# Reordering of the kernel's opening: input loads, first attention norm, router columns and rotary tables

A Trainium2 kernel in Tile, reviewed for correctness before it was run.

## The reference

~~~python
import numpy as np
import jax
import jax.numpy as jnp
def _softmax(x, axis=-1):
    return jax.nn.softmax(x, axis=axis)
def _gelu(x):
    return jax.nn.gelu(x, approximate=True)
def _silu(x):
    return jax.nn.silu(x)
def _sigmoid(x):
    return jax.nn.sigmoid(x)
def _layernorm(x, axis=-1, eps=1e-05):
    m = jnp.mean(x, axis=axis, keepdims=True)
    v = jnp.var(x, axis=axis, keepdims=True)
    return (x - m) / jnp.sqrt(v + eps)
def _scatter_add(tgt, idx, src, axis=0):
    return tgt.at[idx].add(src)
def _segment_sum(src, seg, n):
    return jax.ops.segment_sum(src, seg, n)
kernel_name = 'mk_seq_preln_d1_jaxref_r8_f1b352'
def setup_inputs(seed: int=0):
    np.random.seed(seed)
    _w = jnp.asarray
    def _L0_attn_setup():
        import jax, jax.numpy as jnp
        import numpy as np
        import math
        S = 128
        EPS = 1e-05
        def _rope_seq(x):
            B, L, two, s = x.shape
            half = s // 2
            pos = jnp.arange(L, dtype=jnp.float32)[:, None]
            inv_freq = 10000.0 ** (jnp.arange(half, dtype=jnp.float32) / half)
            sinusoid = pos[..., None] * inv_freq[None, None, :]
            sin = jnp.sin(sinusoid)
            cos = jnp.cos(sinusoid)
            x1, x2 = jnp.split(x, 2, axis=-1)
            return jnp.concatenate([x1 * cos - x2 * sin, x2 * cos + x1 * sin], axis=-1)
        key = jax.random.key(seed)
        ks = jax.random.split(key, 8)
        B, L, D = (8, 128, 128)
        E = 2 * D
        x = jax.random.normal(ks[0], (B, L, D), dtype=jnp.float32)
        g = jnp.ones((1,), dtype=jnp.float32)
        uv_w = jax.random.normal(ks[1], (2 * E + S, D), dtype=jnp.float32) * 0.02
        gamma = jax.random.uniform(ks[2], (2, S), dtype=jnp.float32)
        beta = jax.random.uniform(ks[3], (2, S), dtype=jnp.float32)
        w_rel = jax.random.uniform(ks[4], (2 * L - 1,), dtype=jnp.float32)
        o_w = jax.random.normal(ks[5], (D, E), dtype=jnp.float32) * 0.02
        res_scale = jnp.ones((D,), dtype=jnp.float32)
        return {'x': x, 'g': g, 'uv_w': uv_w, 'gamma': gamma, 'beta': beta, 'w_rel': w_rel, 'o_w': o_w, 'res_scale': res_scale}
    _L0_attn_in = _L0_attn_setup()
    def _L0_ffn_setup():
        import jax, jax.numpy as jnp
        import numpy as np
        B, S, H, F, E, K = (4, 512, 128, 512, 8, 2)
        LN_EPS = 1e-05
        key = jax.random.key(seed)
        kx, kr, k1, k2 = jax.random.split(key, 4)
        x = jax.random.normal(kx, (B, S, H), dtype=jnp.float32)
        gamma = jnp.ones((H,), jnp.float32)
        beta = jnp.zeros((H,), jnp.float32)
        Wr = jax.random.normal(kr, (H, E), jnp.float32) * 0.02
        br = jnp.zeros((E,), jnp.float32)
        W1 = jax.random.normal(k1, (E, H, F), jnp.float32) * (1.0 / np.sqrt(H))
        b1 = jnp.zeros((E, F), jnp.float32)
        W2 = jax.random.normal(k2, (E, F, H), jnp.float32) * (1.0 / np.sqrt(F))
        b2 = jnp.zeros((E, H), jnp.float32)
        return {'x': x, 'gamma': gamma, 'beta': beta, 'Wr': Wr, 'br': br, 'W1': W1, 'b1': b1, 'W2': W2, 'b2': b2}
    _L0_ffn_in = _L0_ffn_setup()
    _d = {'L0_attn_x': _L0_attn_in['x'], 'L0_attn_g': _L0_attn_in['g'], 'L0_attn_uv_w': _L0_attn_in['uv_w'], 'L0_attn_gamma': _L0_attn_in['gamma'], 'L0_attn_beta': _L0_attn_in['beta'], 'L0_attn_w_rel': _L0_attn_in['w_rel'], 'L0_attn_o_w': _L0_attn_in['o_w'], 'L0_attn_res_scale': _L0_attn_in['res_scale'], 'L0_ffn_gamma': _L0_ffn_in['gamma'], 'L0_ffn_beta': _L0_ffn_in['beta'], 'L0_ffn_Wr': _L0_ffn_in['Wr'], 'L0_ffn_br': _L0_ffn_in['br'], 'L0_ffn_W1': _L0_ffn_in['W1'], 'L0_ffn_b1': _L0_ffn_in['b1'], 'L0_ffn_W2': _L0_ffn_in['W2'], 'L0_ffn_b2': _L0_ffn_in['b2']}
    _x0 = _d['L0_attn_x']
    _d['L0_attn_x'] = jax.random.normal(jax.random.fold_in(jax.random.key(seed), 1), (8, 512, 128), dtype=_x0.dtype)
    del _x0
    return _d
def reference(L0_attn_x, L0_attn_g, L0_attn_uv_w, L0_attn_gamma, L0_attn_beta, L0_attn_w_rel, L0_attn_o_w, L0_attn_res_scale, L0_ffn_gamma, L0_ffn_beta, L0_ffn_Wr, L0_ffn_br, L0_ffn_W1, L0_ffn_b1, L0_ffn_W2, L0_ffn_b2):
    def _L0_attn_ref(x, g, uv_w, gamma, beta, w_rel, o_w, res_scale):
        import jax, jax.numpy as jnp
        import numpy as np
        import math
        S = 128
        EPS = 1e-05
        def _rope_seq(x):
            B, L, two, s = x.shape
            half = s // 2
            pos = jnp.arange(L, dtype=jnp.float32)[:, None]
            inv_freq = 10000.0 ** (jnp.arange(half, dtype=jnp.float32) / half)
            sinusoid = pos[..., None] * inv_freq[None, None, :]
            sin = jnp.sin(sinusoid)
            cos = jnp.cos(sinusoid)
            x1, x2 = jnp.split(x, 2, axis=-1)
            return jnp.concatenate([x1 * cos - x2 * sin, x2 * cos + x1 * sin], axis=-1)
        B, L, D = x.shape
        E = (uv_w.shape[0] - S) // 2
        sqrt_s = math.sqrt(S)
        norm = jnp.linalg.norm(x, axis=-1, keepdims=True) * D ** (-0.5)
        xn = x / jnp.maximum(norm, EPS) * g
        uv = jax.nn.silu(xn @ uv_w.T)
        u = uv[..., :E]
        v = uv[..., E:2 * E]
        base = uv[..., 2 * E:]
        base = base[:, :, None, :] * gamma[None, None] + beta
        base = _rope_seq(base)
        q = base[:, :, 0]
        k = base[:, :, 1]
        qk = jnp.einsum('bis,bjs->bij', q, k)
        idx = jnp.arange(L)[None, :] - jnp.arange(L)[:, None] + (L - 1)
        qk = qk + w_rel[idx][None]
        kernel = jnp.square(jax.nn.relu(qk / sqrt_s))
        out = u * jnp.einsum('bij,bje->bie', kernel, v)
        out = out @ o_w.T
        return x * res_scale + out
    def _L0_ffn_ref(x, gamma, beta, Wr, br, W1, b1, W2, b2):
        import jax, jax.numpy as jnp
        import numpy as np
        B, S, H, F, E, K = (4, 512, 128, 512, 8, 2)
        LN_EPS = 1e-05
        residual = x
        mu = jnp.mean(x, axis=-1, keepdims=True)
        var = jnp.var(x, axis=-1, keepdims=True)
        xn = (x - mu) * jax.lax.rsqrt(var + LN_EPS) * gamma + beta
        probs = jax.nn.softmax(xn @ Wr + br, axis=-1)
        scores, idx = jax.lax.top_k(probs, K)
        def expert_fn(w):
            W1_e, b1_e, W2_e, b2_e = w
            return jax.nn.relu(xn @ W1_e + b1_e) @ W2_e + b2_e
        full = jax.lax.map(expert_fn, (W1, b1, W2, b2))
        full = jnp.moveaxis(full, 0, 2)
        c = jnp.einsum('ef,efh->eh', jax.nn.relu(b1), W2) + b2
        c_total = c.sum(axis=0)
        sel_full = jnp.take_along_axis(full, idx[..., None], axis=2)
        c_sel = c[idx]
        output = jnp.sum(scores[..., None] * (sel_full - c_sel + c_total), axis=2)
        return residual + output
    x = L0_attn_x
    x = x + _L0_attn_ref(_layernorm(x, axis=-1), L0_attn_g, L0_attn_uv_w, L0_attn_gamma, L0_attn_beta, L0_attn_w_rel, L0_attn_o_w, L0_attn_res_scale)
    x = x + _L0_ffn_ref(_layernorm(x, axis=-1), L0_ffn_gamma, L0_ffn_beta, L0_ffn_Wr, L0_ffn_br, L0_ffn_W1, L0_ffn_b1, L0_ffn_W2, L0_ffn_b2)
    return x
_drawn_inputs = setup_inputs
def setup_inputs(seed=0):
    import zlib
    import numpy as np
    out = dict(_drawn_inputs(seed))
    spreads = {'L0_attn_res_scale': (1.0, 0.2),
     'L0_ffn_gamma': (1.0, 0.2),
     'L0_ffn_beta': (0.0, 0.1),
     'L0_ffn_br': (0.0, 0.1),
     'L0_ffn_b1': (0.0, 0.1),
     'L0_ffn_b2': (0.0, 0.1)}
    factors = {}
    for name, (base, spread) in spreads.items():
        noise = np.random.default_rng([zlib.crc32(name.encode()), seed]).standard_normal(out[name].shape)
        drawn = base * np.exp(spread * noise) if base else spread * noise
        out[name] = jnp.asarray(drawn.astype(out[name].dtype))
    for name, factor in factors.items():
        out[name] = (out[name] * factor).astype(out[name].dtype)
    return out
~~~

## The kernel before

This version passed the check below.

Parts that the change does not touch are left out, as marked.

~~~python
import math
from contextlib import ExitStack
from functools import partial
import numpy as np
import concourse.bass as bass
import concourse.tile as tile
from concourse import mybir
from concourse._compat import with_exitstack
from concourse.masks import make_identity
F32 = mybir.dt.float32
BF16 = mybir.dt.bfloat16
I32 = mybir.dt.int32
AF = mybir.ActivationFunctionType
ALU = mybir.AluOpType
AX = mybir.AxisListType
PSUM = bass.MemoryType.PSUM
ENG = mybir.EngineType
P = 128
T = 256
PLANS = (2, 6)
def _blocks(B, L):
    return 2 ** int(math.log2(B * L // T) + 1)
def _slots(B, L, NE):
    whole = 2 * B * L // T - _planned(PLANS[1] - 1, L, NE)
    order = []
    for i in range(whole):
        order.append((2, i))
        if i < NE - 1:
            order.append((1, i))
    return order
def _planned(b, L, NE):
# ... lines 32 to 73 left out
):
    nc = tc.nc
    B, L, D = x.shape
    E = owT.shape[0]
    NE = wr.shape[1]
    F = (we.shape[2] * P) // (2 * P + 1)
    NFC = F // P
    NT = L // P
    NEC = E // P
    BW = 2 * L - P
    EPS = 1e-5
    N = B * L
    J = T // P
    BLOCKS = _blocks(B, L)
    SH = int(math.log2(T))
    PAY = D + 1
    DR = D + NE
    const = ctx.enter_context(tc.tile_pool(name="const", bufs=1))
    io = ctx.enter_context(tc.tile_pool(name="io", bufs=3))
    work = ctx.enter_context(tc.tile_pool(name="work", bufs=2))
    small = ctx.enter_context(tc.tile_pool(name="small", bufs=3))
    dram = ctx.enter_context(
        tc.tile_pool(name="dram", bufs=1, space=bass.MemoryType.DRAM)
    )
    ps = ctx.enter_context(tc.tile_pool(name="ps", bufs=4, space=PSUM))
    ps_h = ctx.enter_context(tc.tile_pool(name="ps_h", bufs=2, space=PSUM))
    ps_f = ctx.enter_context(tc.tile_pool(name="ps_f", bufs=2, space=PSUM))
    runs = [[], [(None, None)]]
    def pool(ins, group=None):
        if group is None or group != runs[1][-1][0]:
            runs[0], runs[1] = runs[1], []
        for _, other in runs[0]:
            if other is None:
                continue
            tc.add_manual_dep(
                ins.ins,
                other.name,
                mybir.DependencyInfo(
                    mybir.DependencyClass.NoSync, mybir.DependencyReason.DATA
                ),
                reason="order",
            )
        runs[1].append((group, ins.ins))
        return ins
    def ordered(ins, after):
        for other in after:
            tc.add_manual_dep(
                ins,
                other.name,
                mybir.DependencyInfo(
                    mybir.DependencyClass.Sync, mybir.DependencyReason.DATA
                ),
                reason="all of the rows",
            )
    side = []
    def drip(n):
        while n > 0 and side:
            if next(side[0], side) is side:
                side.pop(0)
            else:
                n -= 1
    def drip_all():
        drip(1 << 30)
    waiting = {"rows": [], "ys": []}
    def scatter(group):
        i = waiting[group].pop(0)()
        return i
    def pace(ins):
        for group in ("rows", "ys"):
            if waiting[group]:
                ordered(scatter(group), [ins.ins])
                return
    def scatter_all(group, leave=0):
        while len(waiting[group]) > leave:
            scatter(group)
    grouped = {"rows": [], "ys": []}
    def apart(ins, group, after=(), beside=()):
        if grouped[group]:
            tc.declare_no_dep(
                ins, group=group, keep=[*after, *beside], reason="other rows"
            )
        tc.add_to_no_dep_group(group, ins)
        grouped[group].append(ins)
        ordered(ins, after)
    x1_all = const.tile([P, B * NT, DR], F32, name="x1_all")
    def load_x(b):
        t = x1_all[:, b * NT : (b + 1) * NT, :D]
        nc.sync.dma_start(t, x[b].rearrange("(c p) d -> p c d", p=P))
        return t
    nc.scalar.preload_act_table(AF.Silu)
    xs = [load_x(0)]
    BASE = 2 * E + 2 * NE
    uv_sb = const.tile([D, BASE + P], F32, name="uv_sb")
    nc.sync.dma_start(uv_sb[:, BASE:], uvT[:, 2 * E :])
    cos_sb = work.tile([P, L], F32, tag="sc", name="cos_sb")
    nc.sync.dma_start(cos_sb, cosT)
    sin_sb = work.tile([P, L], F32, tag="sc", name="sin_sb")
    nc.sync.dma_start(sin_sb, sinT)
    gb_sb = const.tile([P, 8], F32, name="gb_sb")
    nc.scalar.dma_start(gb_sb, gbcols)
    g_sb = const.tile([P, 1], F32, name="g_sb")
    nc.scalar.dma_start(g_sb, g.to_broadcast([P, 1]))
    wr_sb = const.tile([D, NE], F32, name="wr_sb")
    nc.scalar.dma_start(wr_sb, wr)
    fgb_sb = const.tile([P, 3], F32, name="fgb_sb")
    nc.scalar.dma_start(fgb_sb, fgb)
    xs.append(load_x(1))
    nc.sync.dma_start(uv_sb[:, : 2 * E], uvT[:, : 2 * E])
    bias_sb = const.tile([P, BW], F32, name="bias_sb")
    nc.sync.dma_start(bias_sb, rel)
    rs_sb = const.tile([P, D], F32, name="rs_sb")
    nc.sync.dma_start(rs_sb, res_scale.to_broadcast([P, D]))
    for b in range(2, B):
        xs.append(load_x(b))
    rb1 = const.tile([P, NE, NFC], F32, name="rb1")
    nc.sync.dma_start(rb1, b1T)
    ow_sb = const.tile([P, NEC, DR], F32, name="ow_sb")
    nc.sync.dma_start(ow_sb[:, :, :D], owT.rearrange("(c p) d -> p c d", p=P))
    own_sb = work.tile([P, E], F32, tag="xl", name="own_sb")
    nc.sync.dma_start(own_sb, ow)
    br_sb = const.tile([P, NE], F32, name="br_sb")
    nc.sync.dma_start(br_sb, br.to_broadcast([P, NE]))
    cst_sb = const.tile([P, cst.shape[1]], F32, name="cst_sb")
    nc.sync.dma_start(cst_sb, cst)
    ids_sb = const.tile([P, N // P, 2], I32, name="ids_sb")
    nc.sync.dma_start(ids_sb, ids)
    b2_sb = const.tile([NE, D], F32, name="b2_sb")
    nc.sync.dma_start(b2_sb, b2)
    def cc(name):
        at, n = consts[name]
        return cst_sb[:, at : at + n]
    ident = const.tile([P, P], F32, name="ident")
    make_identity(nc, ident)
    ones = const.tile([P, P], F32, name="ones")
    nc.vector.memset(ones, 1.0)
    ones_bf = const.tile([P, P], BF16, name="ones_bf")
    nc.vector.memset(ones_bf, 1.0)
    seen0 = const.tile([P, NE], BF16, name="seen0")
    nc.vector.memset(seen0, 0.0)
    mhalf = const.tile([P, 2 * B * NT], F32, name="mhalf")
    nc.vector.memset(mhalf, -0.5)
    WE_BUFS = 7
    no_rows = const.tile([P, NT, PAY], F32, name="no_rows")
    pool(nc.gpsimd.memset(no_rows, 0.0))
    pool(nc.gpsimd.memset(no_rows[:, :, D:].bitcast(I32), 2 * N))
    rows = dram.tile([T + NE * BLOCKS * T, PAY], F32, name="rows")
    by_expert = rows[T:, :].rearrange("(e r) d -> e r d", e=NE)
    ys = dram.tile([2 * N, D], F32, name="ys")
    lg_all = const.tile([P, B * NT, NE], F32, name="lg_all")
    mv_all = const.tile([P, B * NT, 2], F32, name="mv_all")
    top_all = const.tile([P, 2, B * NT], F32, name="top_all")
    gc = const.tile([P, 2, L], F32, name="gc")
    gs = const.tile([P, 2, L], F32, name="gs")
    gb = const.tile([P, 2, L], F32, name="gb")
    def swapped_tables():
        for j in range(2):
            pool(
                nc.gpsimd.tensor_scalar(
                    gs[:, j], sin_sb, gb_sb[:, 2 + j : 3 + j], None, ALU.mult
                )
            )
    def rope_tables():
        for j in range(2):
            nc.vector.tensor_scalar(
                gc[:, j], cos_sb, gb_sb[:, j : j + 1], None, ALU.mult
            )
        for j in range(2):
            nc.vector.tensor_scalar(
                gb[:, j], cos_sb, gb_sb[:, 4 + j : 5 + j], None, ALU.mult
            )
            nc.vector.scalar_tensor_tensor(
                gb[:, j], sin_sb, gb_sb[:, 6 + j : 7 + j], gb[:, j], ALU.mult, ALU.add
            )
    def moments(mv, src, name):
        st = small.tile([P, NT, 6], F32, tag="st", name=f"st_{name}")
        for c in range(NT):
            ins = nc.vector.bn_stats(st[:, c, :], src[:, c, :])
            if c % 2:
                pace(ins)
            drip(1)
        for c in range(NT):
            nc.vector.bn_aggr(mv[:, c, :], st[:, c, :])
    norms = {}
    mv_a = const.tile([P, B * NT, 2], F32, name="mv_a")
    def attention_norms(batches):
        at, n = batches[0] * NT, len(batches) * NT
        mean, var = mv_a[:, at : at + n, 0], mv_a[:, at : at + n, 1]
        name = f"n{batches[0]}"
        sc = const.tile([P, 2, n], F32, name=f"sc_{name}")
        nc.vector.tensor_scalar(sc[:, 1], var, EPS**3, None, ALU.max)
        nc.vector.tensor_scalar(sc[:, 0], var, EPS, None, ALU.add)
        flat = sc.rearrange("p k n -> p (k n)")
        pool(nc.gpsimd.tensor_tensor(flat, flat, mhalf[:, : 2 * n], ALU.pow))
        yield
        of = const.tile([P, 2, n], F32, name=f"of_{name}")
        for k in (1, 0):
            nc.vector.scalar_tensor_tensor(
                of[:, k], mean, -1.0, sc[:, k], ALU.mult, ALU.mult
            )
        back = const.tile([P, 2, n], F32, name=f"back_{name}")
        nc.vector.reciprocal(back[:, 0], sc[:, 1])
        nc.vector.tensor_tensor(back[:, 1], back[:, 0], sc[:, 0], ALU.mult)
        for i, b in enumerate(batches):
            norms[b] = [t[:, :, i * NT : (i + 1) * NT] for t in (sc, of, back)]
        yield
    def first_norm():
        mean, var = mv_a[:, :NT, 0], mv_a[:, :NT, 1]
        sc = const.tile([P, 2, NT], F32, name="sc_first")
        nc.vector.tensor_scalar(sc[:, 1], var, EPS**3, None, ALU.max)
        pool(nc.gpsimd.tensor_tensor(sc[:, 1], sc[:, 1], mhalf[:, :NT], ALU.pow))
        nc.vector.tensor_scalar(sc[:, 0], var, EPS, None, ALU.add)
        pool(nc.gpsimd.tensor_tensor(sc[:, 0], sc[:, 0], mhalf[:, :NT], ALU.pow))
        router_scaled()
        xn = work.tile([P, NT, D], F32, tag="xn", name="xn_first")
        for c in range(NT):
            nc.vector.tensor_scalar(
                xn[:, c],
                xs[0][:, c],
                mean[:, c : c + 1],
                sc[:, 1, c : c + 1],
                ALU.subtract,
                ALU.mult,
            )
        A[0]["xn"] = xn
        of = const.tile([P, 2, NT], F32, name="of_first")
        back = const.tile([P, 2, NT], F32, name="back_first")
        yield
        nc.vector.scalar_tensor_tensor(
            of[:, 0], mean, -1.0, sc[:, 0], ALU.mult, ALU.mult
        )
        nc.vector.reciprocal(back[:, 0], sc[:, 1])
        nc.vector.tensor_tensor(back[:, 1], back[:, 0], sc[:, 0], ALU.mult)
        norms[0] = (sc, of, back)
        yield
    def scaled(dst, src, scale, offset):
        for c in range(NT):
            nc.scalar.activation(
                dst[:, c],
                src(c),
                AF.Identity,
                bias=offset[:, c : c + 1],
                scale=scale[:, c : c + 1],
            )
    w = small.tile([P, NE], F32, tag="rest", name="router")
    mean_of = work.tile([P, P], F32, tag="ua", name="mean_of")
    nc.vector.memset(mean_of, 1.0 / D)
    def router_scaled():
        nc.vector.tensor_scalar(w, wr_sb, fgb_sb[:, 0:1], None, ALU.mult)
        nc.vector.tensor_scalar(beta, ones, fgb_sb[:, 1:2], None, ALU.mult)
    def router_columns():
        pm = ps_f.tile([P, NE], F32, tag="pf", name="pmean")
        nc.tensor.matmul(pm, mean_of, w, start=True, stop=True)
        W = uv_sb[:, 2 * E : 2 * E + NE]
        nc.vector.tensor_tensor(W, w, pm, ALU.subtract)
        nc.vector.tensor_scalar(
            uv_sb[:, 2 * E + NE : BASE], W, fgb_sb[:, 2:3], None, ALU.mult
        )
    beta = work.tile([P, P], F32, tag="pay", name="beta", bufs=3)
    def router_out():
        pw = ps_f.tile([P, NEC + 1, NE], F32, tag="pf", name="prouter")
        W = uv_sb[:, 2 * E : 2 * E + NE]
        for c in range(NEC):
            nc.tensor.matmul(
                pw[:, c], own_sb[:, c * P : (c + 1) * P], W, start=True, stop=True
            )
        nc.tensor.matmul(pw[:, NEC], beta, wr_sb, start=True, stop=True)
        nc.vector.tensor_copy(ow_sb[:, :, D:], pw[:, :NEC])
        nc.vector.tensor_tensor(br_sb, br_sb, pw[:, NEC], ALU.add)
    A = [dict() for _ in range(B)]
    def normed(b):
        sc, of, _ = norms[b]
        xn = work.tile([P, NT, D], F32, tag="xn", name=f"xn_{b}")
        scaled(xn, lambda c: xs[b][:, c, :], sc[:, 1], of[:, 1])
        A[b]["xn"] = xn
    def lined(b):
        sc, of, _ = norms[b]
        xl = work.tile([P, NT, D], F32, tag="xl", name=f"xl_{b}")
        scaled(xl, lambda c: xs[b][:, c, :], sc[:, 0], of[:, 0])
        A[b]["xl"] = xl
    def over_experts(t):
        return t.unsqueeze(2).to_broadcast([P, NT, NE])
    def over_tokens(t):
        return t.unsqueeze(1).to_broadcast([P, NT, NE])
    def residual(b):
        lx, back = A[b]["lx"], norms[b][2]
        t = lx.rearrange("p n (k e) -> p n k e", k=2)
        pool(
            nc.gpsimd.tensor_tensor(
                t,
                t,
                back.rearrange("p k n -> p n k")
                .unsqueeze(3)
                .to_broadcast([P, NT, 2, NE]),
                ALU.mult,
            )
        )
        e = work.tile([P, NT, DR], F32, tag="xr", name=f"xr_{b}")
        pool(
            nc.gpsimd.tensor_tensor(
                e[:, :, D:], lx[:, :, :NE], lx[:, :, NE:], ALU.add
            )
        )
        xr = e[:, :, :D]
        pool(
            nc.gpsimd.tensor_tensor(
                xr,
                A[b]["xl"],
                rs_sb.unsqueeze(1).to_broadcast([P, NT, D]),
                ALU.mult,
            )
        )
        pool(nc.gpsimd.tensor_tensor(xr, xr, xs[b], ALU.add))
        A[b]["xr"] = e
    def transposed(src, name, home=ps, tag="ps"):
        pt = home.tile([P, L], F32, tag=tag, name=f"pt_{name}")
        for c in range(NT):
            nc.tensor.transpose(pt[:, c * P : (c + 1) * P], src(c), ident)
        return pt
    def turned(b):
        pt = transposed(lambda c: A[b]["xn"][:, c, :], f"a{b}")
        xnT = work.tile([P, L], F32, tag="xnT", name=f"xnT_{b}")
        nc.scalar.copy(xnT, pt)
        A[b]["xnT"] = xnT
    def projected(b, col, name, home=ps, tag="ps"):
        pp = home.tile([P, L], F32, tag=tag, name=name)
# ... lines 399 to 402 left out
    def base(b):
        pb = projected(b, BASE, f"pb_{b}", ps_f, "pf")
        bT = work.tile([P, L], F32, tag="bT", name=f"bT_{b}")
        nc.scalar.activation(bT, pb, AF.Silu, scale=g_sb)
        bsT = work.tile([P, L], F32, tag="bsT", name=f"bsT_{b}")
        h = P // 2
        nc.scalar.activation(bsT[:h], pb[h:], AF.Silu, scale=g_sb[h:])
        nc.scalar.activation(bsT[h:], pb[:h], AF.Silu, scale=g_sb[:h])
        A[b].update(bT=bT, bsT=bsT)
    def values(b):
        v = work.tile([P, NT, E], F32, tag="v", name=f"v_{b}")
        lx = small.tile([P, NT, 2 * NE], F32, tag="lx", name=f"lx_{b}", bufs=2)
        for c in range(NT):
            pv = ps.tile([P, E + 2 * NE], F32, tag="ps", name=f"pv_{b}_{c}")
# ... lines 417 to 422 left out
            )
            nc.scalar.activation(v[:, c, :], pv[:, :E], AF.Silu, scale=g_sb)
            nc.scalar.copy(lx[:, c, :], pv[:, E:])
        A[b]["lx"] = lx
        A[b]["v"] = v
    def gates(b):
        u = work.tile([P, NEC, L], F32, tag="u", name=f"u_{b}")
        for c in range(NEC):
            pu = projected(b, c * P, f"pu_{b}_{c}")
            nc.scalar.activation(u[:, c, :], pu, AF.Silu, scale=g_sb)
        A[b]["u"] = u
    def roped(b, mid=None):
        def both(t):
            return t.unsqueeze(1).to_broadcast([P, 2, L])
        t = work.tile([P, 2, L], F32, tag="rope_t", name=f"rope_t_{b}", bufs=1)
        r = work.tile([P, 2, L], F32, tag="rope", name=f"rope_{b}")
        for o, x0, x1, op in (
            (r, both(A[b]["bT"]), gc, ALU.mult),
            (t, both(A[b]["bsT"]), gs, ALU.mult),
            (r, r, t, ALU.add),
            (r, r, gb, ALU.add),
        ):
            ins = nc.vector.tensor_tensor(o, x0, x1, op)
# ... lines 446 to 451 left out
    def scores(b):
        q, k = A[b]["q"], A[b]["k"]
        kern = work.tile([P, NT, L], F32, tag="kern", name=f"kern_{b}")
        for jt in range(NT):
            psc = ps.tile([P, L], F32, tag="ps", name=f"psc_{b}_{jt}")
# ... lines 457 to 459 left out
            t = work.tile([P, L], F32, tag="sc", name=f"sc_{b}_{jt}")
# ... lines 461 to 474 left out
    def mixed(b, c):
        v, kern = A[b]["v"], A[b]["kern"]
        if c == 0:
            A[b]["ua"] = work.tile([P, NEC, L], F32, tag="ua", name=f"ua_{b}")
        home, tag = ((ps, "ps"), (ps_h, "ph"))[c if b < 6 else 0]
        pav = home.tile([P, L], F32, tag=tag, name=f"pav_{b}_{c}")
# ... lines 481 to 499 left out
    def merged(b):
        x1 = x1_all[:, b * NT : (b + 1) * NT, :]
        for h, (home, tag) in enumerate(((ps_h, "ph"), (ps_f, "pf"))):
            po = home.tile([P, NT // 2, DR], F32, tag=tag, name=f"pout_{b}_{h}")
# ... lines 504 to 519 left out
    s_all = const.tile([P, B, 2, NT], F32, name="s_all")
    o_all = const.tile([P, B, 2, NT], F32, name="o_all")
    def route_moments(b):
# ... lines 523 to 529 left out
        flat = s.rearrange("p k n -> p (k n)")
        pool(nc.gpsimd.tensor_tensor(flat, flat, mhalf[:, : 2 * NT], ALU.pow))
        A[b].update(s=s, o=o, mean=mv[:, :, 0])
    def payload_scales(b):
# ... lines 534 to 537 left out
    def payload(b):
        rows_written(b - 2)
        s, o = A[b]["s"][:, 0], A[b]["o"][:, 0]
        pay = work.tile([P, NT, 2, PAY], F32, tag="pay", name=f"pay_{b}", bufs=3)
# ... lines 542 to 552 left out
    def choose(b):
# ... lines 554 to 559 left out
        one = small.tile([P, 2, NT, NE], F32, tag="one", name=f"one_{b}")
        def first_max(t, k):
# ... lines 562 to 569 left out
            at = small.tile([P, NT], F32, tag=f"top{k}", name=f"top{k}_{b}")
# ... lines 571 to 575 left out
        rest = small.tile([P, NT, NE], F32, tag="rest", name=f"rest_{b}")
# ... lines 577 to 579 left out
        mask = small.tile([P, NT, NE], BF16, tag="mask", name=f"mask_{b}")
# ... lines 581 to 583 left out
    def ranked(b):
# ... lines 585 to 588 left out
        pr = ps_f.tile([P, NT, NE], F32, tag="pf", name=f"pr_{b}")
# ... lines 590 to 598 left out
    def placed(b):
        place = small.tile([P, NT, NE], F32, tag="place", name=f"place_{b}")
# ... lines 601 to 605 left out
        at = small.tile([P, 2 * NT], I32, tag="at", name=f"at_{b}")
# ... lines 607 to 611 left out
    def count(b):
        n = small.tile([P, NE], F32, tag="n", name=f"n_{b}")
# ... lines 614 to 616 left out
        s = small.tile([P, NE], BF16, tag="seen", name=f"seen_{b}", bufs=4)
        nc.vector.tensor_tensor(s, n, A[b]["seen"], ALU.add)
        seen.append(s)
    row_writes = []
    def rows_written(b):
# ... lines 622 to 625 left out
    def dispatch(b):
        at, pay = A[b]["at"], A[b]["pay"]
        def one(c, k):
            i = pool(
                nc.gpsimd.indirect_dma_start(
                    out=rows[:, :],
                    out_offset=bass.IndirectOffsetOnAxis(
# ... lines 633 to 639 left out
            apart(i, "rows", fills[: b + 2])
            row_writes.append(i)
            return i
        scatter_all("rows")
        for c in range(NT):
            for k in range(2):
                waiting["rows"].append(partial(one, c, k))
    ext = const.tile([P, 4, NE], F32, name="ext")
    nc.vector.memset(ext[:, 0], 0.0)
    old = const.tile([P, 2, NE], F32, name="old")
    def counted(b):
        pn = ps_f.tile([P, NE], F32, tag="pf", name=f"pn_{b}")
        nc.tensor.matmul(pn, ones_bf, seen[b + 1], start=True, stop=True)
        n = small.tile([P, NE], F32, tag="pn", name=f"count_{b}")
        nc.vector.tensor_copy(n, pn)
        A[b]["pn"] = n
    def blocks(b, dst, more):
        ni = small.tile([P, NE], I32, tag="ni", name=f"n_int_{b}_{more}")
# ... lines 658 to 673 left out
    def table(name, n, at, end, halves):
        first = small.tile([P, n], F32, tag="first", name=f"first_{name}")
        nc.vector.tensor_tensor(first, end, halves[0], ALU.subtract)
        yield
        what = small.tile([P, n], F32, tag="what", name=f"what_{name}")
        nc.vector.tensor_tensor(what, halves[1], first, ALU.subtract)
        yield
        mine = small.tile([P, n], F32, tag="mine", name=f"mine_{name}")
# ... lines 682 to 687 left out
        where = const.tile([P, 1], I32, name=f"where_{name}")
# ... lines 689 to 692 left out
    def summed(name, n, halves):
        end = small.tile([P, n], F32, tag="end", name=f"end_{name}")
# ... lines 695 to 699 left out
    def plan(b, K):
# ... lines 701 to 704 left out
        halves = small.tile([P, n, NE], F32, tag="halves", name=f"halves_{b}")
        nc.vector.tensor_tensor(halves, ext[:, 1 : n + 1], ext[:, :n], ALU.subtract)
        yield
        at = small.tile([P, n, NE], F32, tag="from", name=f"from_{b}")
# ... lines 709 to 727 left out
    def last_plan(z):
        n = 5 * NE
        halves = const.tile([P, 5, NE], F32, name="halves_last")
        at = const.tile([P, 5, NE], F32, name="from_last")
        ni = small.tile([P, NE], I32, tag="ni", name="n_int_last")
# ... lines 733 to 736 left out
        single = small.tile([P, NE], F32, tag="single", name="single")
# ... lines 738 to 767 left out
        t = small.tile([P, 3], F32, tag="slot", name="slot_last")
# ... lines 769 to 791 left out
    def fill(lo, hi):
        new = []
        if lo == 0:
            new.append(
                nc.sync.dma_start(
                    rows[:T, :].rearrange("(p j) d -> p j d", j=J), no_rows[:, :J, :]
                ).ins
            )
        for b in range(lo, hi):
# ... lines 801 to 807 left out
            ).ins
            new.append(i)
        for i in new:
            tc.add_to_no_dep_group("rows", i)
            grouped["rows"].append(i)
            fills.append(i)
    acc = const.tile([P, 2, D], F32, name="c_parts")
    c_total = const.tile([P, D], F32, name="c_total")
    W = {}
    def own_load(e):
        w = work.tile([P, 2, F], F32, tag="rope", name=f"wo_{e}")
# ... lines 819 to 830 left out
    def own_terms():
        pt = ps_f.tile([P, D], F32, tag="pf", name="pc_total")
# ... lines 833 to 844 left out
    S = {}
    writes = []
    def step_loads(s, plan_of, i, size, b):
# ... lines 848 to 852 left out
        w = io.tile([P, we.shape[2]], F32, tag="we", name=f"we_{s}", bufs=WE_BUFS)
        nc.sync.dma_start(w, we[bass.ds(e, 1)].rearrange("o p f -> (o p) f"))
        xs_t = io.tile([P, J, PAY], F32, tag="xs", name=f"xs_{s}", bufs=8)[:, :size]
# ... lines 856 to 859 left out
        apart(load.ins, "rows", fills + row_writes)
        S[s] = dict(xs=xs_t, w=w, size=size)
    def step_turned(s):
        n = S[s]["size"]
        px = ps_f.tile([P, n * P], F32, tag="pf", name=f"px_{s}")
        for j in range(n):
            nc.tensor.transpose(
                px[:, j * P : (j + 1) * P], S[s]["xs"][:, j, :D], ident
            )
        tag = f"xT{n}"
# ... lines 870 to 872 left out
        xT = work.tile([P, n * P], F32, tag=tag, name=f"xT_{s}")
        ins = nc.scalar.activation(
            xT, px, AF.Identity, bias=fgb_neg[:, 1:2], scale=fgb_neg[:, 0:1]
        )
        if state["free"]:
            pace(ins)
        at = small.tile([P, J], I32, tag="own", name=f"own_{s}", bufs=10)
        nc.scalar.copy(at[:, :n], S[s]["xs"][:, :, D].bitcast(I32))
        S[s]["at"] = at
        b1 = S[s]["w"][:, 2 * F :]
        m = small.tile([P, 2, NFC], F32, tag="m", name=f"m_{s}", bufs=4)
        nc.scalar.activation(m[:, 0], b1, AF.Relu, scale=-1.0)
        nc.scalar.activation(m[:, 1], b1, AF.Relu)
        S[s].update(xT=xT, m=m)
    def step_hidden(s, parts=1):
# ... lines 888 to 892 left out
        h = work.tile([P, NFC, n], F32, tag=tag, name=f"h_{s}")
        size = n // parts
        for k in range(parts):
            at = slice(k * size, (k + 1) * size)
            for i in range(NFC // 2):
                home, tag = (ps, "ps") if state["free"] else (ps_h, "ph")
                ph = home.tile([P, 2, size], F32, tag=tag, name=f"ph_{s}_{k}_{i}")
# ... lines 900 to 920 left out
    def step_out(s, parts=1):
        w, h, n = S[s]["w"], S[s]["h"], S[s]["size"]
        scatter_all("ys", 12 if s < n_first else 6)
        y = io.tile([P, n, D], F32, tag=f"y{n}", name=f"y_{s}", bufs=7 if n > 1 else 4)
        size = n // parts
        for k in range(parts):
            home, tag = (ps_h, "ph") if state["free"] else (ps_f, "pf")
            py = home.tile([P, size, D], F32, tag=tag, name=f"py_{s}_{k}")
# ... lines 929 to 939 left out
            if state["free"]:
                ins = nc.scalar.activation(part, py, AF.Copy, scale=-1.0)
            else:
                ins = nc.vector.tensor_scalar(part, py, -1.0, None, ALU.mult)
# ... lines 944 to 948 left out
    def step_sent(s, blocks):
        y, at = S[s]["y"], S[s]["at"]
        def one(j):
            i = pool(
                nc.gpsimd.indirect_dma_start(
                    out=ys[:, :],
                    out_offset=bass.IndirectOffsetOnAxis(
# ... lines 956 to 964 left out
            apart(i, "ys")
            writes.append(i)
            return i
        for j in blocks:
            waiting["ys"].append(partial(one, j))
    def written(s):
        n = sum(todo[i][2] for i in range(s))
# ... lines 972 to 974 left out
    sc_all = const.tile([P, 2, B * NT], F32, name="scores")
    s_sum = const.tile([P, B * NT], F32, name="scores_sum")
    def softmax():
        n = B * NT
        p = const.tile([P, n, NE], F32, name="probs")
# ... lines 980 to 1009 left out
    def combined(b, after):
        tag = ("v", "u", "ua", "pay")[b % 4]
        y = work.tile(
# ... lines 1013 to 1015 left out
        apart(i, "ys", after, reads)
        reads.append(i)
        A[b]["Y"] = y
    def finished(b):
        y, x1 = A[b]["Y"], A[b]["x1"]
        for c in range(NT):
            at = b * NT + c
            nc.scalar.activation(
                y[:, c, 1, :], y[:, c, 1, :], AF.Copy, scale=sc_all[:, 1, at : at + 1]
            )
            nc.vector.scalar_tensor_tensor(
                x1[:, c, :],
                y[:, c, 0, :],
                sc_all[:, 0, at : at + 1],
                x1[:, c, :],
                ALU.mult,
                ALU.add,
            )
        nc.vector.tensor_tensor(x1, x1, y[:, :, 1, :], ALU.add)
    def stored(b):
        nc.sync.dma_start(out[b].rearrange("(c p) d -> p c d", p=P), A[b]["x1"])
    state = dict(s=0, out=0, loaded=0, turned=0, rate=1, free=False, x=0, h=0)
    todo = []
    def more_steps(which, sizes, b):
        for i, size in enumerate(sizes):
            todo.append((which, i, size, b))
    AHEAD = 4
    WARM = 3
    def load_steps(upto):
        while state["loaded"] < min(upto, len(todo)):
            s = state["loaded"]
            step_loads(s, *todo[s])
            state["loaded"] += 1
    def turn_step(s):
        if s == state["turned"] and s < len(todo):
            step_turned(s)
            state["turned"] += 1
    def unit(mid=None, rate=1):
        s = state["s"]
        deep = 2 if state["free"] else 1
        state["rate"] = rate
        load_steps(s + 1 + AHEAD)
        if s < len(todo):
            turn_step(s)
            for _ in step_hidden(s):
                pass
        for ahead in range(1, deep + 1):
            turn_step(s + ahead)
        if mid:
            mid()
        while state["out"] <= s - deep:
            for _ in step_out(state["out"]):
                pass
            state["out"] += 1
        state["s"] += 1
    def last_unit():
        s = NSTEPS - 1
        for _ in step_out(s - 2):
            pass
        for _ in zip(step_hidden(s, 2), step_out(s - 1, 2)):
            pass
        for _ in step_out(s, 2):
            scatter_all("ys")
    plans = {
        b: _planned(b, L, NE) - (_planned(b - 1, L, NE) if b > PLANS[0] else 0)
        for b in range(*PLANS)
    }
    slots = _slots(B, L, NE)
    n_first = sum(plans.values())
    NSTEPS = n_first + len(slots)
    def held(blocks):
        return n_first + blocks + NE - 1
    old_done = {3: held(NE + 1), 4: held(5 * 2 * L // T + NE - n_first)}
    with tc.manual_schedule(engines={ENG.PE, ENG.Activation, ENG.DVE, ENG.SP}):
        tri_bf = const.tile([P, P], BF16, name="tri_bf")
        fgb_neg = const.tile([P, 3], F32, name="fgb_neg")
        def norm(b):
            moments(mv_a[:, b * NT : (b + 1) * NT, :], xs[b], f"a{b}")
        norms_of = {}
        def norms_begun(*batches):
            norms_of[batches[-1]] = attention_norms(batches)
            next(norms_of[batches[-1]])
        for i in range(WARM):
            warm = ps.tile([P, L], F32, tag="ps", name=f"warm_{i}")
            nc.tensor.matmul(
                warm,
                ones,
                ones.unsqueeze(1).to_broadcast([P, NT, P]),
                start=True,
                stop=True,
            )
        norm(0)
        norms_of[0] = first_norm()
        next(norms_of[0])
        turned(0)
        norm(1)
        base(0)
        norms_begun(1)
        swapped_tables()
        next(norms_of[0])
        rope_tables()
        next(norms_of[1])
        normed(1)
        router_columns()
        fill(0, B)
        def chosen(b):
            side.insert(0, choose(b))
        def route_end(b):
            placed(b)
            count(b)
            dispatch(b)
        def made_plan(b):
            counted(b)
            def chain():
                if b in (3, 4):
                    yield from touched(b)
                if b in plans:
                    where = yield from plan(b, plans[b])
                    more_steps(where, [2] * plans[b], b)
                if b == B - 1:
                    where = yield from last_plan(b)
                    more_steps(where, [size for size, _ in slots], b)
            side.append(chain())
        gates(0)
        turned(1)
        values(0)
        base(1)
        values(1)
        roped(0)
        nc.vector.tensor_scalar(rb1, rb1, 0.0, None, ALU.max)
        norm(2)
        norm(3)
        norms_begun(2, 3)
        lined(0)
        residual(0)
        scores(0)
        next(norms_of[3])
        normed(2)
        roped(1)
        nc.vector.tensor_copy(tri_bf, cc("tri"))
        router_out()
        nc.vector.tensor_scalar(fgb_neg, fgb_sb, -1.0, None, ALU.mult)
        for i in range(1, B):
            if 1 < i < B - 1:
                turned(i + 1)
            mixed(i - 1, 0)
            if i == 1:
                turned(2)
            gated(i - 1, 0)
            if i - 3 in plans:
                made_plan(i - 3)
            if i > 1:
                chosen(i - 2)
                drip(2)
                payload_scales(i - 2)
                drip(2)
            if i + 1 < B:
                base(i + 1)
            if i > 1:
                values(i)
                payload(i - 2)
            if i > 6:
                unit()
            mixed(i - 1, 1)
            if 1 < i < B - 1:
                roped(i + 1, partial(gated, i - 1, 1))
            else:
                gated(i - 1, 1)
            if i == 6:
                turn_step(0)
            lined(i)
            if i + 2 < B:
                if i % 2 == 0:
                    next(norms_of[i + 3])
                normed(i + 2)
            gates(i)
            if i > 5:
                unit()
            residual(i)
            merged(i - 1)
            if i > 5:
                unit(rate=2)
            scores(i)
            if i == 1:
                roped(2)
            if i > 1:
                ranked(i - 2)
            route_moments(i - 1)
            if i > 1:
                route_end(i - 2)
            for b in ((4, 5), (6,), (7,))[i - 1] if i < 4 else ():
                norm(b)
            if i in (1, 3):
                norms_begun(i + 3, i + 4)
            if i > 4:
                drip_all()
                load_steps(AHEAD)
        a, z = B - 2, B - 1
        mixed(z, 0)
        made_plan(a - 1)
        gated(z, 0)
        chosen(a)
        drip(2)
        payload_scales(a)
        drip(2)
        payload(a)
        mixed(z, 1)
        gated(z, 1)
        state["free"] = True
        def last_merged():
            merged(z)
            route_moments(z)
        def last_payload():
            ranked(a)
            route_end(a)
            payload_scales(z)
            payload(z)
            chosen(z)
        def last_routed():
            ranked(z)
# ... lines 1236 to 1253 left out
        def own():
# ... lines 1255 to 1261 left out
            for b in range(B):
                yield from own_added(b)
        side.append(own())
        while state["s"] < NSTEPS - 1:
            unit()
            s = state["s"]
            next(probs, None)
            if b < B and s > 18:
                rest_of(b)
# ... lines 1271 to 1311 left out
):
    import concourse.bacc as bacc
    from concourse.bass_utils import run_bass_kernel_spmd
    B, L, D = L0_attn_x.shape
    S = L0_attn_gamma.shape[1]
    NE, F = L0_ffn_b1.shape
# ... lines 1318 to 1351 left out
    args = [
        nc.dram_tensor(n, a.shape, mybir.dt.from_np(a.dtype), kind="ExternalInput").ap()
        for n, a in arrays.items()
    ]
    args.append(nc.dram_tensor("out_x", (B, L, D), F32, kind="ExternalOutput").ap())
# ... lines 1357 to 1361 left out
~~~

## The change

The change shortens the start of the kernel by reordering the work that precedes the first projections. Batch 1 is loaded earlier, and the first norm becomes a four-stage generator so that its second scale no longer sits between the first one and the normalised tile. Half of the `gb` rotary table is computed on the Scalar engine instead of the Vector engine. The router's scaled weights and mean-removed columns are issued before `base(0)`, while the other engines wait for inputs.

~~~diff
--- before.py
+++ after.py
@@ -164,8 +164,9 @@
     xs = [load_x(0)]
     BASE = 2 * E + 2 * NE
     uv_sb = const.tile([D, BASE + P], F32, name="uv_sb")
     nc.sync.dma_start(uv_sb[:, BASE:], uvT[:, 2 * E :])
+    xs.append(load_x(1))
     cos_sb = work.tile([P, L], F32, tag="sc", name="cos_sb")
     nc.sync.dma_start(cos_sb, cosT)
     sin_sb = work.tile([P, L], F32, tag="sc", name="sin_sb")
     nc.sync.dma_start(sin_sb, sinT)
@@ -176,9 +177,8 @@
     wr_sb = const.tile([D, NE], F32, name="wr_sb")
     nc.scalar.dma_start(wr_sb, wr)
     fgb_sb = const.tile([P, 3], F32, name="fgb_sb")
     nc.scalar.dma_start(fgb_sb, fgb)
-    xs.append(load_x(1))
     nc.sync.dma_start(uv_sb[:, : 2 * E], uvT[:, : 2 * E])
     bias_sb = const.tile([P, BW], F32, name="bias_sb")
     nc.sync.dma_start(bias_sb, rel)
     rs_sb = const.tile([P, D], F32, name="rs_sb")
@@ -224,8 +224,13 @@
     top_all = const.tile([P, 2, B * NT], F32, name="top_all")
     gc = const.tile([P, 2, L], F32, name="gc")
     gs = const.tile([P, 2, L], F32, name="gs")
     gb = const.tile([P, 2, L], F32, name="gb")
+    def table_parts():
+        for j in range(2):
+            nc.scalar.activation(
+                gb[:, j], cos_sb, AF.Identity, scale=gb_sb[:, 4 + j : 5 + j]
+            )
     def swapped_tables():
         for j in range(2):
             pool(
                 nc.gpsimd.tensor_scalar(
@@ -237,11 +242,8 @@
             nc.vector.tensor_scalar(
                 gc[:, j], cos_sb, gb_sb[:, j : j + 1], None, ALU.mult
             )
         for j in range(2):
-            nc.vector.tensor_scalar(
-                gb[:, j], cos_sb, gb_sb[:, 4 + j : 5 + j], None, ALU.mult
-            )
             nc.vector.scalar_tensor_tensor(
                 gb[:, j], sin_sb, gb_sb[:, 6 + j : 7 + j], gb[:, j], ALU.mult, ALU.add
             )
     def moments(mv, src, name):
@@ -281,10 +283,9 @@
         sc = const.tile([P, 2, NT], F32, name="sc_first")
         nc.vector.tensor_scalar(sc[:, 1], var, EPS**3, None, ALU.max)
         pool(nc.gpsimd.tensor_tensor(sc[:, 1], sc[:, 1], mhalf[:, :NT], ALU.pow))
         nc.vector.tensor_scalar(sc[:, 0], var, EPS, None, ALU.add)
-        pool(nc.gpsimd.tensor_tensor(sc[:, 0], sc[:, 0], mhalf[:, :NT], ALU.pow))
-        router_scaled()
+        yield
         xn = work.tile([P, NT, D], F32, tag="xn", name="xn_first")
         for c in range(NT):
             nc.vector.tensor_scalar(
                 xn[:, c],
@@ -296,8 +297,10 @@
             )
         A[0]["xn"] = xn
         of = const.tile([P, 2, NT], F32, name="of_first")
         back = const.tile([P, 2, NT], F32, name="back_first")
+        yield
+        pool(nc.gpsimd.tensor_tensor(sc[:, 0], sc[:, 0], mhalf[:, :NT], ALU.pow))
         yield
         nc.vector.scalar_tensor_tensor(
             of[:, 0], mean, -1.0, sc[:, 0], ALU.mult, ALU.mult
         )
@@ -1106,18 +1109,21 @@
             )
         norm(0)
         norms_of[0] = first_norm()
         next(norms_of[0])
-        turned(0)
         norm(1)
-        base(0)
         norms_begun(1)
+        router_scaled()
         swapped_tables()
         next(norms_of[0])
+        table_parts()
+        turned(0)
+        router_columns()
+        next(norms_of[1])
+        next(norms_of[0])
+        normed(1)
+        base(0)
         rope_tables()
-        next(norms_of[1])
-        normed(1)
-        router_columns()
         fill(0, B)
         def chosen(b):
             side.insert(0, choose(b))
         def route_end(b):
@@ -1141,8 +1147,9 @@
         values(0)
         base(1)
         values(1)
         roped(0)
+        next(norms_of[0])
         nc.vector.tensor_scalar(rb1, rb1, 0.0, None, ALU.max)
         norm(2)
         norm(3)
         norms_begun(2, 3)
~~~

## The check

The check is the build for the chip, then a run in the instruction-level simulator with its race detector on. The run must end, and the outputs must be finite and agree with the reference within bounds. The ways it can end:

A. it passes
B. a data race: two accesses to the same memory (SBUF, PSUM or DRAM) that nothing orders, a PSUM bank conflict among them
C. a semaphore race: a wait that different increments can meet, or an increment or clear that is not ordered with a wait and can change what the wait sees
D. deadlock or hang: instructions wait on each other for ever, whether the build finds the cycle, the simulator stops, or the run times out
E. NaN or inf turns up in an output or on the way
F. wrong values: finite, but they differ from the reference by more than the check allows
G. a read of memory that was never written or still holds another tile's data, or an access out of bounds
H. the build refuses the kernel: no space, an operand or instruction that the hardware rules do not allow, or a check of the builder such as low-precision accumulation
I. the chip stops the program with an error

## The review, before the run

The PE, Activation, DVE and SP streams run in code order under `manual_schedule`, and Pool is chained by `pool()`. The risks are therefore a value used before its generator stage has run, a cycle between in-order engines, and a table now written by two engines.

**Generator stages.** `first_norm` now has four yields.
- Next 1 follows creation. It issues max, the `sc[:, 1]` power, and the add into `sc[:, 0]`.
- Next 2 follows `swapped_tables()`. It writes `xn` and sets `A[0]["xn"]`, and `turned(0)` comes after it.
- Next 3 follows `next(norms_of[1])`. It issues the Pool power on `sc[:, 0]`.
- Next 4 follows `roped(0)`. It writes `of` and `back` and sets `norms[0]`.

The first users of `norms[0]` are `lined(0)` and `residual(0)`, both after next 4. No fifth call exists, so StopIteration cannot arise. `norms_of[1]` still gets two calls, and `normed(1)` follows the second.

**Router.** `router_scaled()` left the generator and is called once, before `router_columns()`. `w` is therefore written before `matmul(pm, mean_of, w, ...)`, and `beta` before `router_out()`. The columns `uv_sb[:, 2 * E : BASE]` are written before `values(0)` reads them. They are disjoint from both DMA destinations in `uv_sb`.

**The `gb` table, least trusted.** ACT writes `gb[:, j]` in `table_parts()`. DVE then updates it in place in `rope_tables()`, which comes later in the code, so Tile sees an ordinary cross-engine read after write. Both halves are written before `roped(0)` reads `gb`. Shapes agree: `[P, L]` in and out, with a `[P, 1]` scale. An activation with a pointer scale and no bias already occurs as `AF.Silu, scale=g_sb`, and Identity is already used in `scaled`. The product is the same fp32 multiply up to rounding.

**Slot reuse.** `cos_sb` and `sin_sb` hold both `sc` slots. `cos_sb` gains an ACT reader, which its release must include. The next `sc` tile comes in `scores(0)`, after every reader. `xn_first` and `xn_1` fill the two `xn` slots, and `xn_2` comes after `turned(0)`. No tile was added, so space is unchanged.

**PSUM.** The order on `pf` is now `pmean`, `pb_0`, `pb_1`, `prouter`, over two slots. `pb_1` waits for DVE to finish with `pmean`, and DVE does that before `rope_tables()` without needing `base(1)`. The first four `ps` tiles are the three warm ones and `pt_a0`, as before. Each matmul here is a single start/stop group.

**Cycles.**
- DVE: norm 0, norm 1, `router_scaled`, `xn`, router columns, batch 1 offsets, rope tables.
- PE: transposes, `pmean`, `pb_0`.
- ACT: `table_parts`, `xnT` copy, `normed(1)`, Silu of `pb_0`.
- Pool: power 0, power 1, two `gs` products, power on `sc[:, 0]`.

DVE's `xn` waits on the first Pool power, which needs DVE's earlier max. The transposes wait on `xn`. `pmean` waits on `w` and not on ACT. The router columns wait on `pmean`. `normed(1)` waits on DVE after that. `pb_0` waits on the ACT copy, which precedes `normed(1)`. The last Pool power sits behind `sin_sb`'s DMA, but DVE first needs its result after `roped(0)`. Every edge points to earlier code.

**Loads.** `xs` is still filled in order 0, 1, then 2 to B−1; the old append is removed. The destinations are disjoint slices of `x1_all`. `gb_sb`, `wr_sb` and `fgb_sb` are issued on the ACT queue ahead of ACT's compute, so DVE's wait for them can end.

**Numerics.** The norm formulas and epsilons are unchanged. `sc[:, 0]` gets its add in stage 1 and its power in stage 3, and nothing reads it in between.

Chances: A 94%, B 1%, C 0.5%, D 2%, E 0.5%, F 0.5%, G 0.5%, H 1%, I 0%.

Forecast: A

## The result

The version passed the check.

## An earlier try

An earlier version of this change read memory that it had not written, or went out of bounds:

~~~text
RuntimeError: Attempt to read data for sbuf tensor uv_sb_81 (id: 7) accessed memory that's partially uninitialized
~~~

From that version to this one:

~~~diff
--- before.py
+++ after.py
@@ -1111,18 +1111,19 @@
         norms_of[0] = first_norm()
         next(norms_of[0])
         norm(1)
         norms_begun(1)
         router_scaled()
         swapped_tables()
         next(norms_of[0])
         table_parts()
         turned(0)
+        router_columns()
         next(norms_of[1])
         next(norms_of[0])
         normed(1)
         base(0)
         rope_tables()
         fill(0, B)
         def chosen(b):
             side.insert(0, choose(b))
         def route_end(b):
@@ -1140,19 +1141,19 @@
                 if b == B - 1:
                     where = yield from last_plan(b)
                     more_steps(where, [size for size, _ in slots], b)
             side.append(chain())
         gates(0)
         turned(1)
         values(0)
         base(1)
         values(1)
-        roped(0, router_columns)
+        roped(0)
         next(norms_of[0])
         nc.vector.tensor_scalar(rb1, rb1, 0.0, None, ALU.max)
         norm(2)
         norm(3)
         norms_begun(2, 3)
         lined(0)
         residual(0)
         scores(0)
         next(norms_of[3])
~~~

## Which parts matter

Each of these was run through the same check:

- the change without its part at lines 168 to 168 (from `cos_sb = work.tile([P, L], F32, tag="sc", name="cos_sb")`) of the kernel before: was refused by the build ("IndexError: list index out of range /   line 1364, in kernel: preln_attn_moe_kernel(tc, *args, consts) /   line 1213, in preln_attn_moe_kernel: norm(b)")
- the change without its part at lines 180 to 180 (from `xs.append(load_x(1))`) of the kernel before: gave wrong values ("output 0 (8, 512, 128): relative error 1.223e+00 (under 2e-2 is asked for); farthest at (6, 1, 123): 14.028119087219238 for -10.593770027160645")

## Why

**Router columns of `uv_sb`.** Two DMAs fill `uv_sb[:, BASE:]` and `uv_sb[:, : 2 * E]`. The gap `2 * E : BASE` is written only by `router_columns()`. `values(0)` allocates `pv` as `[P, E + 2 * NE]` and copies `pv[:, E:]` into `lx`, so its matmuls evidently read that gap; the matmul lines themselves are left out.

Here `router_columns()` stands right after `turned(0)`, well before `values(0)`. Tile then sees a write followed by a read and orders the two.

The earlier try shows that the call must come before `values(0)`. It had `roped(0, router_columns)`, after both `values(0)` and `values(1)`. The run stopped with "sbuf tensor uv_sb_81 (id: 7) accessed memory that's partially uninitialized". "Partially" fits a tensor whose other columns had been loaded. Tile orders accesses in the order the code gives; it does not move a later write in front of an earlier read.

**The list `xs`.** It is indexed by batch but filled by position, so moving batch 1's load needs both the new append and the removal of the old one.
- Without the new append, `xs` holds batches 0 and 2 to 7. That is seven entries, indices 0 to 6. The loop's `norm(b)` with `b` equal to 7 raises the `IndexError`.
- Without the removal, it holds 0, 1, 1, 2 to 7. Then `xs[2]` is batch 1, and every later index is one batch behind. All addresses are valid and ordered, so the only sign was wrong values: relative error 1.223, farthest in batch 6.

**Generator stages.** `first_norm` has four yields and four `next(norms_of[0])` calls. Stage 2 sets `A[0]["xn"]` before `turned(0)`. Stage 3 raises `sc[:, 0]` to the power. Stage 4 sets `norms[0]` before `lined(0)` and `residual(0)`. Without the new call after `roped(0)`, `lined(0)` would look up a `norms[0]` that does not exist (not run).

**`gb` on two engines.** Activation writes `gb[:, j]` in `table_parts()`. DVE later updates it in place in `rope_tables()`. Tile derives the semaphore from that code order. With the two calls swapped, DVE would read `gb` unwritten (not run).

**The `pf` slots.** The order is `pmean`, `pb_0`, `pb_1` over two buffers. `pmean` holds the first slot until DVE has subtracted it from `w`, and `pb_1` is the first tile that needs a freed slot. That subtraction reads `w` and `pmean` and comes earlier in code than `rope_tables()`. The DVE work in front of it waits on loads and on the first Pool power, not on `base(0)` or `base(1)`, so no cycle closes.

**Not settled.** The pass covers the stage placement, the engine split and the slot order together. No run separates them. Nothing shown says whether the new order is faster.

## On a chip

`table_parts()` moves a product from DVE to ScalarE; the Trainium skill's page "ScalarE: Activation LUTs" lists identity with a table-generation budget of 1 ULP and says cheap functions such as identity sit in every table set, so no large difference is expected on a chip. No chip run is shown, so the exact rounding and the gain in time stay open.

## The review in hindsight

The forecast was right, and two lines of the review match what the other runs show. "The columns `uv_sb[:, 2 * E : BASE]` are written before `values(0)` reads them" is the condition the earlier try broke. "`xs` is still filled in order 0, 1, then 2 to B−1; the old append is removed" is the condition that both runs with a part left out broke.

The stage-by-stage count of `first_norm` against its `next` calls, and the tracing of each in-order engine, addressed a value used before its stage and a cycle between engines.

One ranking stays untested. The review called the `gb` table least trusted, though it is a plain write followed by a read in code order, and no run tests it alone. The places shown to fail, in other versions, were the late-written columns of `uv_sb`, which get two sentences, and the position-indexed `xs`, which is left to the loads near the end.

## What to carry to other kernels

When a producer is moved later or into a callback, list every consumer of the exact columns it writes. A tensor loaded by DMA can still have a gap that only compute fills, and the scheduler will not move the write ahead of an earlier read.

When a load that appends to a list is moved, check both the added and the removed append, and check the number and the order of the entries. One entry too few failed the build here, and one too many gave finite wrong values that only the comparison with the reference caught.
